# A change to a kernel

A Trainium2 kernel in raw Bass. Each change is traced through the code before it is run; then its result is given, and at the end why.

## The inputs

From the reference program:

~~~python
kernel_name = 'mk_pixart_seq_d2_seqx_r8_73e909'
~~~

The reference program's inputs, by name, type and shape:

~~~text
x: float32 [2, 512, 128]
ctx_1024: float32 [2, 77, 128]
cond_1024: float32 [2, 128]
L0_xcond_ln1_g: float32 [128]
L0_xcond_ln1_b: float32 [128]
L0_xcond_aff1_w: float32 [128, 256]
L0_xcond_aff1_b: float32 [256]
L0_xcond_ln2_g: float32 [128]
L0_xcond_ln2_b: float32 [128]
L0_xcond_aff2_w: float32 [128, 256]
L0_xcond_aff2_b: float32 [256]
L0_xcond_sa_qw: float32 [128, 128]
L0_xcond_sa_qb: float32 [128]
L0_xcond_sa_kw: float32 [128, 128]
L0_xcond_sa_kb: float32 [128]
L0_xcond_sa_vw: float32 [128, 128]
L0_xcond_sa_vb: float32 [128]
L0_xcond_sa_ow: float32 [128, 128]
L0_xcond_sa_ob: float32 [128]
L0_xcond_ca_qw: float32 [128, 128]
L0_xcond_ca_qb: float32 [128]
L0_xcond_ca_kw: float32 [128, 128]
L0_xcond_ca_kb: float32 [128]
L0_xcond_ca_vw: float32 [128, 128]
L0_xcond_ca_vb: float32 [128]
L0_xcond_ca_ow: float32 [128, 128]
L0_xcond_ca_ob: float32 [128]
L0_xcond_ffn_w1: float32 [128, 512]
L0_xcond_ffn_b1: float32 [512]
L0_xcond_ffn_w2: float32 [512, 128]
L0_xcond_ffn_b2: float32 [128]
L1_xcond_ln_gamma: float32 [128]
L1_xcond_ln_beta: float32 [128]
L1_xcond_Wq: float32 [128, 128]
L1_xcond_Wk: float32 [128, 128]
L1_xcond_Wv: float32 [128, 128]
L1_xcond_router_W: float32 [384, 3]
L1_xcond_router_b: float32 [3]
L1_xcond_e_w1: float32 [3, 384, 256]
L1_xcond_e_b1: float32 [3, 256]
L1_xcond_e_w2: float32 [3, 256, 128]
L1_xcond_e_b2: float32 [3, 128]
L1_xcond_gate_w1: float32 [384, 128]
L1_xcond_gate_b1: float32 [128]
L1_xcond_gate_w2: float32 [128, 128]
L1_xcond_gate_b2: float32 [128]
L1_xcond_out_w: float32 [128, 128]
L1_xcond_out_b: float32 [128]
~~~

## The kernel

This version passes the check below. Parts that the changes do not touch are left out, as marked.

~~~python
from contextlib import ExitStack
import concourse.bass as bass
from concourse import mybir
F32 = mybir.dt.float32
BF16 = mybir.dt.bfloat16
ALU = mybir.AluOpType
ACT = mybir.ActivationFunctionType
AX = mybir.AxisListType
B, L, D = 2, 512, 128
H, DH = 16, 8
LC = 77
DFF = 512
P = 128
QT = L // P
E, RH = 3, 256
RC = RH // P
NE = E * RC + 1
NF = DFF // P
EPS = 1e-5
SCALE = 1.0 / (DH ** 0.5)
SCALE1 = D ** -0.5
HEADS = 4
GROUPS = H // HEADS
PARTS = 3
Q_RUNS = [(0, 0, 3), (3, 1, 2), (5, 2, 1)]
K_RUNS = [(5, None, 1), (3, None, 2), (0, None, 3)]
STACK_DMAS = 16 * 3
STRIP_DMAS = 16 * 2
STACK = 6 * DH
STRIP = 64
VECTORS = [("ln1_g", 1), ("ln1_b", 1), ("aff1_b", 2), ("ln2_g", 1), ("ln2_b", 1), ("aff2_b", 2),
           ("sa_qb", 1), ("sa_kb", 1), ("sa_vb", 1), ("sa_ob", 1), ("ca_qb", 1), ("ca_kb", 1),
           ("ca_vb", 1), ("ca_ob", 1), ("ffn_b1", DFF // P), ("ffn_b2", 1), ("ln_gamma", 1),
           ("ln_beta", 1), ("e_b1", E * RC), ("gate_b1", 1), ("gate_b2", 1), ("out_b", 1),
           ("cond", B)]
EARLY = [("vec", sum(n for _, n in VECTORS)), ("aff1_w", 2 * D), ("sa_qw", D), ("sa_kw", D),
         ("sa_vw", D)]
LATE = [("ctxT", B * LC), ("ca_kw", D), ("ca_vw", D), ("Wk", D), ("WqT", D), ("Wv", D),
        ("sa_ow", D), ("ca_qw", D), ("ca_ow", D), ("aff2_w", 2 * D), ("ffn_w1", DFF),
        ("ffn_w2", DFF), ("router_W", 3 * E), ("e_w1", 3 * E * RH), ("e_w2", E * RC * D),
        ("gate_w1", 3 * D), ("gate_w2", D), ("out_w", D)]
def places(fields):
    at, out = 0, {}
    for name, n in fields:
        out[name] = at
        at += n
    return out, at
VEC_AT, _ = places(VECTORS)
EARLY_AT, EARLY_N = places(EARLY)
LATE_AT, LATE_N = places(LATE)
SELF, CROSS = 0, 1
TWO_ONES = 1 + 0x3F80 / 2 ** 23
EVENTS = (4 * QT, 4)
OPENING = 6
WARM = 8
NORM_OPEN = 3
ROUND = ("M", 0, 1, "M", "V", "M", 2, "M", 3)
WITH_V = ROUND.index("V")
RING = GROUPS
HIDDEN_RING = (3, 6)
def plan():
    steps = []
    units = [(kind, b, g) for kind in (SELF, CROSS) for b in range(B) for g in range(GROUPS)]
    rounds = [(u, kt) for u in units for kt in range(QT if u[0] == SELF else 1)]
    todo = [(u, e) for u in units for e in range(EVENTS[u[0]])]
    due = {}
    reach = 2 * GROUPS
    def maxima(last_unit):
        if todo and units.index(todo[0][0]) < last_unit:
            u, e = todo.pop(0)
            steps.append(("maxima", u, e))
            if e == EVENTS[u[0]] - 1:
                steps.append(("split",) + u)
    def put(n, place, step):
        due.setdefault((n, place), []).append(step)
    def flush(warms):
        for where in sorted(due):
            for step in due[where]:
                if step[0] in ("natural", "turn", "project"):
                    steps.append(("open", warms))
                if step[0] != "reach":
                    steps.append(step)
        due.clear()
        steps.append(("open", warms))
# ... lines 85 to 90 left out
    for n, (unit, kt) in enumerate(rounds):
        kind, b, g = unit
        at = units.index(unit)
        last = kt == (QT if kind == SELF else 1) - 1
        if unit == (CROSS, 1, 0):
            steps.append(("values",) + rounds[n - 1] + (n - 1,))
            flush(NORM_OPEN)
            few = EVENTS[CROSS] // 2
            for step in (("norm", 0, 0), ("norm_back", 0, 0)):
                steps.append(step)
                for _ in range(2 * few):
                    maxima(len(units))
                    steps.append(("open", NORM_OPEN if step[0] == "norm" else 1))
            for k in range(2 * GROUPS - 4):
                for _ in range(few):
# ... lines 106 to 115 left out
                put(n + c // 2, WITH_V - 1 + 2 * (c % 2), ("ffn2", 0, c))
            put(n + 2, 0, ("norm", 1, 0))
            put(n + 3, len(ROUND) - 1, ("norm_back", 1, 0))
        if kind == SELF and kt == 2 and units[at + 1][0] == SELF:
            put(n, WITH_V + 1, ("mrows",) + units[at + 1])
        if unit == (SELF, 1, GROUPS - 1):
            put(n, WITH_V + 1, ("mrows", CROSS, 0, kt))
        if last and g % 2 == 1:
            r = g // 2
            put(n + 1, WITH_V + 1, ("gather", kind, b, r))
            put(n + 2, 0, ("natural", kind, b, r))
            put(n + 2, 1, ("normalise", kind, b, r))
            if r == 1:
                put(n + 2, WITH_V + 2, ("turn", kind, b))
                put(n + 3, WITH_V - 1, ("project", kind, b))
                put(n + 3, WITH_V, ("residual", kind, b))
                if kind == SELF:
                    put(n + 3, len(ROUND) - 1, ("queries", b))
                    put(n + 4, 1, ("rests", b))
                    put(n + 5, len(ROUND) - 1, ("reach", (3 + b) * GROUPS))
        for place, token in enumerate(ROUND):
            for step in due.pop((n, place), []):
                if step[0] == "reach":
                    reach = step[1]
                else:
                    steps.append(step)
            if token == "M":
                maxima(reach)
            elif token == "V" and n and unit != (CROSS, 1, 0):
                steps.append(("values",) + rounds[n - 1] + (n - 1,))
            elif token == "V":
                if n == 0:
                    steps.extend([("warm",)] * 2)
            else:
                steps.append(("scores", unit, kt, n, token))
                steps.append(("exps", unit, kt, n, token))
    steps += [("values",) + rounds[-1] + (len(rounds) - 1,), ("gather", CROSS, 1, 1)]
    steps += [("context", 0), ("natural", CROSS, 1, 1), ("hidden_x", 0, 0), ("normalise", CROSS, 1, 1)]
    steps += [("turn", CROSS, 1), ("hidden_x", 0, 1), ("context_probs", 0), ("project", CROSS, 1), ("residual", CROSS, 1)]
    steps += [("context_value", 0), ("norm", 0, 1)]
    steps += [("hidden_ev", 0, 0), ("router", 0), ("hidden_ev", 0, 1)]
    steps += hidden(0, 2, 3)
    steps += [("norm_back", 0, 1), ("router_probs", 0)]
    steps += hidden(0, 3, NE)
    steps += [("ffn1", 1, c) for c in range(NF)] + [("spread", 0)]
    steps += [("ffn2", 1, c) for c in range(NF)] + [("combine", 0, 0), ("norm", 1, 1)]
    steps += [("combine", 0, c) for c in range(1, 5)] + [("norm_back", 1, 1)]
    steps += [("combine", 0, c) for c in range(5, E * RC)] + [("context", 1), ("routed", 0), ("out", 0)]
    steps += [("hidden_x", 1, c) for c in range(3)] + [("context_probs", 1)]
    steps += [("hidden_x", 1, 3), ("context_value", 1), ("hidden_x", 1, 4), ("hidden_x", 1, 5)]
    steps += [("hidden_ev", 1, 0), ("router", 1)] + [("hidden_ev", 1, c) for c in range(1, 4)]
    steps += [("router_probs", 1), ("hidden_ev", 1, 4), ("hidden_ev", 1, 5)] + hidden(1, 6, NE)
    steps += [("spread", 1)] + [("combine", 1, c) for c in range(E * RC)] + [("routed", 1), ("out", 1)]
    return steps
def hidden(b, first, end):
    return [(half, b, c) for c in range(first, end) for half in ("hidden_x", "hidden_ev")]
def counts(steps):
    seen, out = {}, []
    for s in steps:
        k = s[0]
        out.append(seen.get(k, 0))
        seen[k] = out[-1] + 1
    return out
def block_program(nc, x_nat, x_T, early, late, router_b, e_b2, out_T):
    steps = plan()
    nth = counts(steps)
    TURNS = {"mrows": "mT_out", "natural": "o_out", "turn": "oT_out", "project": "x_out",
             "queries": "rest_qx"}
    bank_reader, before = [], None
    for st, n in zip(steps, nth):
        bank_reader.append(before)
        if st[0] in TURNS:
            before = (TURNS[st[0]], n + 1)
    event_at, ev = {}, 0
    for s in steps:
        if s[0] == "maxima":
            event_at[s[1:]] = ev
            ev += 1
    norm_nth = {s[1:]: nth[i] for i, s in enumerate(steps) if s[0] == "norm"}
    residual_nth = {s[1:]: nth[i] for i, s in enumerate(steps) if s[0] == "residual"}
    ROUNDS = sum(s[0] == "scores" for s in steps) // HEADS
    CROSS_1 = ROUNDS - GROUPS
    split_nth = {s[1:]: nth[i] for i, s in enumerate(steps) if s[0] == "split"}
    mrows_nth = {s[1:]: nth[i] for i, s in enumerate(steps) if s[0] == "mrows"}
    queries_nth = {s[1]: nth[i] for i, s in enumerate(steps) if s[0] == "queries"}
    with ExitStack() as ctx:
        def sb(name, shape, dt=F32):
            return ctx.enter_context(nc.sbuf_tensor(name, shape, dt))
        def psum(name, shape, dt=F32):
            return ctx.enter_context(nc.psum_tensor(name, shape, dt))
        def sem(name):
            return ctx.enter_context(nc.semaphore(name))
        xn = sb("xn", [P, B * QT, D])
        xT = sb("xT", [P, B, L])
        w_early = sb("w_early", [P, EARLY_N])
        w_late = sb("w_late", [P, LATE_N])
        rb_row = sb("rb_row", [1, E])
        b2_rows = sb("b2_rows", [E, D])
        ident = sb("ident", [P, P])
        ident16 = sb("ident16", [P, P], BF16)
        ones_row = sb("ones_row", [1, P])
        pick = sb("pick", [E, E, P])
        half = sb("half", [P, B * QT])
        unread = sb("unread", [P, B * QT])
# ... lines 220 to 227 left out
        QS = sb("QS", [P, B, H // 2, L], BF16)
        KS = sb("KS", [P, B, H // 2, L], BF16)
        QX = sb("QX", [P, B, H // 2, L], BF16)
        KX = sb("KX", [P, H // 2, B * LC], BF16)
# ... lines 232 to 235 left out
        VS = sb("VS", [P, B * QT, H, 32])
        VX = sb("VX", [LC, B, H, 32])
        PT = sb("PT", [P, 2, HEADS, L])
        negm = sb("negm", [P, RING, QT, 2, 2])
        mrest = sb("mrest", [P, RING, QT, 2, 2])
        mpart = sb("mpart", [P, RING, QT, 2, PARTS, 2], BF16)
        mT = sb("mT", [PARTS * HEADS, 2, L], BF16)
        U = sb("U", [P, 2, L])
        rden = sb("rden", [P, 2, QT, 8])
        O = sb("O", [P, QT, D])
        OT = sb("OT", [P, L])
        csa = sb("csa", [P, 2])
        kT1 = sb("kT1", [P, B * LC])
        kfold = sb("kfold", [P, B * LC])
        v1 = sb("v1", [LC, B, D])
        hbias = sb("hbias", [P, E * RC + 1, B])
        rbias = sb("rbias", [P, B, E])
        hT = VS[:, :, :, :].rearrange("p (b a) h c -> p b (a h c)", b=B).rearrange("p b (f t) -> p b f t", t=L)
        s1 = sb("s1", [P, B, QT, LC])
        mx1 = sb("mx1", [P, B, QT])
        sum1 = sb("sum1", [P, B, QT])
        rec1 = sb("rec1", [P, B, QT])
        p1T = sb("p1T", [LC, B, L])
        evT = sb("evT", [P, B, L])
        lg = sb("lg", [P, B, QT, E])
        rmx = sb("rmx", [P, B, QT])
        rsum = sb("rsum", [P, B, QT])
        rrec = sb("rrec", [P, B, QT])
        prT = sb("prT", [E, B, L])
        eh = sb("eh", [P, B, E * RC + 1, L])
        rtT = PT[:, 0, 0:2, :]
        gT = PT[:, 0, 2:4, :]
        dT = PT[:, 1, 0:2, :]
        S = psum("S", [P, 3, 512])
        ST = psum("ST", [P, 3, 512])
        UP = psum("UP", [P, 512])
        MB = psum("MB", [P, 512])
        MB16 = MB[:, :].bitcast(BF16)
        def bank(b, i):
            n = 4 * b + i
            if n < 4:
                return ST[:, n, :] if n < 3 else S[:, 2, :]
            return [S[:, 0, :], S[:, 1, :], UP[:, :], MB[:, :]][n - 4]
        def mlp_bank(b, c):
            return S[:, c % 2, :] if b == 0 else bank(b, c)
        def mlp_out_bank(b):
            return S[:, 0, :] if b == 0 else bank(b, 3)
        def norm_bank(site, b, i):
            return S[:, i, :] if (site, b) == (1, 0) else bank(b, i)
        def hidden_bank(b, c):
            if b == 0:
                return bank(0, c % HIDDEN_RING[0])
            return [bank(1, 0), bank(1, 1), bank(0, 2), bank(0, 3), bank(0, 0), bank(0, 1)][c % HIDDEN_RING[1]]
        scr_q = nc.dram_tensor("scr_q", [2 * B, 6, P, L], BF16, kind="Internal").ap()
        scr_k = nc.dram_tensor("scr_k", [B, 6, P, L], BF16, kind="Internal").ap()
        scr_kx = nc.dram_tensor("scr_kx", [6, P, B * LC], BF16, kind="Internal").ap()
        def ve(name, i=0, n=1):
            at = EARLY_AT["vec"] + VEC_AT[name] + i
            return w_early[:, at:at + n]
        def we(name, i=0, n=D):
            at = EARLY_AT[name] + i * D
            return w_early[:, at:at + n]
        def wl(name, i=0, n=D):
            at = LATE_AT[name] + i * D
            return w_late[:, at:at + n]
        names = """ld_x ld_early ld_xT ld_late ld_small consts ones_set zeros_set
            aff_ready aff_out stats_out rstd_in rstd_out bn_out normed_out normT_ready xnT_out0 xnT_out1
            q_ready k_ready v_ready q1_out k1_out v_out q2_out k2_out rest_q rest_k q3_out k3_out
            stack_q0 stack_q1 stack_k0 stack_k1 stack_qx0 stack_qx1 stack_kx strips_0 strips_1 strips_qx0 strips_qx1
            ctx_ready ctx_v_ready kx1_out kx_rest kx2_out kx3_out strips_kx vx_out kT1_out v1_out
            mod_step kfold_out small_ready small_out
            s_ready max_out mp1 mp2 mparts mrows_ready mT_out mrows_in0 mrows_in1
            st_ready exp_out u_ready u_out nat_ready rden_out o_out turn_ready oT_out
            proj_ready x_out qx_ready qx1_out rest_qx qx2_out qx3_out
            n_ready n_stats n_aggr n_var n_rstd n_normed nT_ready nT_out0 nT_out1
            f_ready f_out f2_ready x3_out l_s_ready l_max l_sub l_exp l_sum l_rec l_p l_pT l_pT_out
            l_ev l_ev_out r_ready r_lg r_mx r_sub r_exp r_sum r_rec r_p r_pT r_pT_out
            e_ready e_out pb_ready e_scaled e2_ready rt_out g2_ready g_out d_ready d_out y_out
            stored""".split()
        s = {n: sem(n) for n in names}
        block = ctx.enter_context(nc.Block())
        @block.sync
        def _(sp):
            sp.dma_start(xn[:, :, :], x_nat).then_inc(s["ld_x"], 16)
            sp.dma_start(w_early[:, :], early).then_inc(s["ld_early"], 16)
            sp.dma_start(w_late[:, :], late).then_inc(s["ld_late"], 16)
            sp.dma_start(xT[:, :, :], x_T).then_inc(s["ld_xT"], 16)
            sp.dma_start(rb_row[:, :], router_b).then_inc(s["ld_small"], 16)
            sp.dma_start(b2_rows[:, :], e_b2).then_inc(s["ld_small"], 16)
            def stack(scr, dense, runs, done, parts, n):
                for at, first, times in runs:
                    if first is None:
                        sp.wait_ge(s[parts[times - 1]], n)
                        src = dense[:, 0:times, :]
                    else:
                        sp.wait_ge(s[parts[first]], n)
                        src = dense[:, first:first + 1, :].to_broadcast([P, times, dense.shape[2]])
                    sp.dma_start(scr[at:at + times].rearrange("i p t -> p i t"), src).then_inc(done, 16)
            def strips(dst, scr, done):
                for q in range(2):
                    sp.dma_start(dst[STRIP * q:STRIP * q + STACK].rearrange("p k t -> p (k t)"),
                                 scr[:, 64 * q:64 * q + 64, :].rearrange("i (d k) t -> i d (k t)", d=DH)
                                 ).then_inc(done, 16)
            for b in range(B):
                stack(scr_q[b], part[:, 0, :, :], Q_RUNS, s[f"stack_q{b}"], ("q1_out", "q2_out", "q3_out"), b + 1)
# ... lines 341 to 351 left out
            for i, step in enumerate(steps):
                if step[0] == "mrows":
                    kind, b, g = step[1:]
                    n = nth[i]
                    sp.wait_ge(s["mT_out"], n + 1)
                    dst = QS if kind == SELF else QX
                    for q in range(2):
                        row = STRIP * q + STACK
# ... lines 360 to 372 left out
        def _(pool):
            g = nc.gpsimd
            g.memset(ident[:, :], 0.0).then_inc(s["zeros_set"], 1)
            g.memset(ident16[:, :], 0.0).then_inc(s["zeros_set"], 1)
            g.memset(pick[:, :, :], 0.0).then_inc(s["zeros_set"], 1)
            g.memset(half[:, :], -0.5).then_inc(s["zeros_set"], 1)
            g.memset(ones_row[:, :], 1.0).then_inc(s["consts"], 1)
            pool.wait_ge(s["zeros_set"], 4)
            for t in (ident, ident16):
                g.affine_select(out=t[:, :], in_=t[:, :], compare_op=ALU.not_equal, fill=1.0, base=0,
                                pattern=[[-1, P]], channel_multiplier=1).then_inc(s["consts"], 1)
            g.affine_select(out=pick[:, :, :], in_=pick[:, :, :], compare_op=ALU.not_equal, fill=1.0,
                            base=0, pattern=[[-1, E], [0, P]], channel_multiplier=1).then_inc(s["consts"], 1)
            for t in (KS[:, :, :, :], KX[:, :, :]):
# ... lines 387 to 417 left out
        def _(pe):
# ... lines 419 to 433 left out
            for b in range(B):
                pe.wait_ge(s[f"xnT_out{b}"], 1)
                mm(ST[:, 2 * b, :] if b else S[:, 0, :], we("sa_qw"), xnT[:, b, :], start=True, stop=True).then_inc(s["q_ready"], 1)
                mm(S[:, 1 + b, :], we("sa_kw"), xnT[:, b, :], start=True, stop=True).then_inc(s["k_ready"], 1)
                if b:
# ... lines 439 to 460 left out
            at += 2
            for c in range(E * RC + 1):
                w = e_w1(wl, c, 2)
                mm(ST[:, 1, at + B * c:at + B * c + B], w, cond, start=True, stop=True)
            at += B * (E * RC + 1)
            pe.wait_ge(s["ld_small"], 32)
            for b in range(B):
# ... lines 468 to 471 left out
            def maxima(unit, e):
# ... lines 473 to 478 left out
                if kind == SELF:
                    pe.wait_ge(s[f"strips_{b}"], 2 * STRIP_DMAS)
                else:
                    pe.wait_ge(s[f"strips_qx{b}"], STRIP_DMAS)
                    pe.wait_ge(s["strips_kx"], STRIP_DMAS)
# ... lines 484 to 489 left out
                if kind == SELF:
                    i, jj = e // 4, e // 2 % 2
                    last = mm(S[:, n % 3, :], QS[r, b, 2 * g + jj, i * P:(i + 1) * P],
                              KS[r, b, 2 * g + jj, :], start=True, stop=True)
                else:
                    for t in range(2):
                        for jj in range(2):
# ... lines 497 to 501 left out
            def scores(unit, kt, n, j):
# ... lines 503 to 514 left out
                if kind == SELF:
                    mm(ST[:, k % 3, :], KS[r, b, block, kt * P:(kt + 1) * P], QS[r, b, block, :],
                       start=True, stop=True).then_inc(s["st_ready"], 1)
                else:
                    mm(ST[0:LC, k % 3, :], KX[r, block, b * LC:(b + 1) * LC], QX[r, b, block, :],
                       start=True, stop=True).then_inc(s["st_ready"], 1)
            def values(unit, kt, n):
                kind, b, g = unit
                nk = QT if kind == SELF else 1
                first = g % 2 == 0 and kt == 0
                final = g % 2 == 1 and kt == nk - 1
                w = (kind * B + b) * 2 + g // 2
                if first:
                    if w:
                        pe.wait_ge(s["u_out"], w)
                    else:
                        pe.wait_ge(s["v_out"], 2 * B)
                    if kind == CROSS:
                        pe.wait_ge(s["vx_out"], 2)
                pe.wait_ge(s["exp_out"], HEADS * (n + 1))
                for j in range(HEADS):
                    h = HEADS * g + j
                    if kind == SELF:
                        last = mm(UP[32 * j:32 * j + 32, :], VS[:, b * QT + kt, h, :], PT[:, n % 2, j, :],
                                  start=first, stop=final)
                    else:
                        last = mm(UP[32 * j:32 * j + 32, :], VX[:, b, h, :], PT[0:LC, n % 2, j, :],
                                  start=first, stop=final)
                last.then_inc(s["u_ready"], 1)
            for i, step in enumerate(steps):
# ... lines 545 to 583 left out
                elif kind == "project":
                    pe.wait_ge(s["oT_out"], nth[i] + 1)
                    mm(MB[:, :], wl("sa_ow" if step[1] == SELF else "ca_ow"), OT[:, :], start=True, stop=True).then_inc(s["proj_ready"], 1)
                elif kind == "queries":
                    b = step[1]
                    pe.wait_ge(s["x_out"], b + 1)
                    mm(MB[:, :], wl("ca_qw"), xT[:, b, :], start=True, stop=True).then_inc(s["qx_ready"], 1)
                elif kind == "norm":
                    site, b = step[1:]
                    if site == 0:
                        pe.wait_ge(s["x_out"], residual_nth[CROSS, b] + 1)
                        if b == 0:
                            pe.wait_ge(s["exp_out"], HEADS * CROSS_1)
                        else:
                            pe.wait_ge(s["nT_out0"], 2)
                    else:
                        pe.wait_ge(s["x3_out"], b + 1)
                    for t in range(QT):
# ... lines 602 to 618 left out
                elif kind == "ffn2":
                    b, c = step[1:]
                    pe.wait_ge(s["f_out"], NF * (b + 1) if c == 0 else NF * b + c + 1)
                    last = mm(mlp_out_bank(b), wl("ffn_w2", c), hT[:, b, c, :], start=(c == 0), stop=(c == NF - 1))
                    if c == NF - 1:
                        last.then_inc(s["f2_ready"], 1)
                elif kind == "context":
                    b = step[1]
                    pe.wait_ge(s[f"nT_out{b}"], 2)
                    if b == 0:
                        pe.wait_ge(s["exp_out"], HEADS * ROUNDS)
                    for t in range(QT):
                        last = mm(bank(b, 2)[:, t * LC:(t + 1) * LC], xnT[:, b, t * P:(t + 1) * P],
                                  kfold[:, b * LC:(b + 1) * LC], start=True, stop=True)
                    last.then_inc(s["l_s_ready"], 1)
                elif kind == "context_probs":
                    b = step[1]
                    pe.wait_ge(s["l_p"], b + 1)
                    for t in range(QT):
                        last = nc.tensor.transpose(bank(b, 3)[0:LC, t * P:(t + 1) * P], s1[:, b, t, :], ident[:, :])
                    last.then_inc(s["l_pT"], 1)
                elif kind == "context_value":
                    b = step[1]
                    pe.wait_ge(s["l_pT_out"], b + 1)
                    mm(bank(b, 2), v1[:, b, :], p1T[:, b, :], start=True, stop=True).then_inc(s["l_ev"], 1)
                elif kind == "router":
                    b = step[1]
                    pe.wait_ge(s["l_ev_out"], b + 1)
                    for t in range(QT):
                        o = bank(b, 3)[:, t * E:(t + 1) * E]
                        mm(o, xnT[:, b, t * P:(t + 1) * P], router_w(w_late, 0), start=True, stop=False)
                        last = mm(o, evT[:, b, t * P:(t + 1) * P], router_w(w_late, 1), start=False, stop=True)
                    last.then_inc(s["r_ready"], 1)
                elif kind == "hidden_x":
                    b, c = step[1:]
                    if c >= HIDDEN_RING[b]:
                        pe.wait_ge(s["e_out"], b * NE + c - HIDDEN_RING[b] + 1)
                    elif b == 1 and c == 3:
                        pe.wait_ge(s["rt_out"], 1)
                    elif b == 1 and c == 4:
                        pe.wait_ge(s["g_out"], 1)
                    elif b == 1 and c == 5:
                        pe.wait_ge(s["d_out"], 1)
                    mm(hidden_bank(b, c), e_w1(wl, c, 0), xnT[:, b, :], start=True, stop=False)
                elif kind == "hidden_ev":
                    b, c = step[1:]
                    pe.wait_ge(s["l_ev_out"], b + 1)
                    mm(hidden_bank(b, c), e_w1(wl, c, 1), evT[:, b, :], start=False, stop=True).then_inc(s["e_ready"], 1)
                elif kind == "router_probs":
                    b = step[1]
                    pe.wait_ge(s["r_p"], b + 1)
                    for t in range(QT):
                        last = nc.tensor.transpose(bank(b, 3)[0:E, t * P:(t + 1) * P], lg[:, b, t, :], ident[:, :])
                    last.then_inc(s["r_pT"], 1)
                elif kind == "spread":
                    b = step[1]
                    pe.wait_ge(s["e_out"], (b + 1) * NE)
                    pe.wait_ge(s["r_pT_out"], b + 1)
                    for e in range(E):
                        mm(bank(b, e), pick[:, e, :], prT[:, b, :], start=True, stop=True).then_inc(s["pb_ready"], 1)
                    mm(bank(b, 3), b2_rows[:, :], prT[:, b, :], start=True, stop=False)
                elif kind == "combine":
                    b, c = step[1:]
                    pe.wait_ge(s["e_scaled"], b * E * RC + c + 1)
                    last = mm(bank(b, 3), wl("e_w2", c), eh[:, b, c, :], start=False, stop=(c == E * RC - 1))
                    if c == E * RC - 1:
                        last.then_inc(s["e2_ready"], 1)
                elif kind == "out":
                    b = step[1]
                    mm(bank(b, 0), wl("gate_w2"), eh[:, b, E * RC, :], start=True, stop=True).then_inc(s["g2_ready"], 1)
                    pe.wait_ge(s["rt_out"], b + 1)
                    mm(bank(b, 1), wl("out_w"), rtT[:, b, :], start=True, stop=True).then_inc(s["d_ready"], 1)
        @block.scalar
        def _(act):
            a = nc.scalar.activation
            def first_part(ps, bias, dense, out_sem):
                a(dense, ps, ACT.Identity, bias=bias).then_inc(out_sem, 1)
            act.wait_ge(s["consts"], 4)
            a(unread[:, :], half[:, :], ACT.Identity)
            act.wait_ge(s["ld_early"], 16)
            act.wait_ge(s["aff_out"], 1)
            act.wait_ge(s["normT_ready"], 1)
            a(xnT[:, 0, :], ST[:, 0, :], ACT.Identity, bias=lnB[:, 0, 0:1], scale=lnA[:, 0, 0:1]).then_inc(s["xnT_out0"], 1)
            def values_out(b):
                act.wait_ge(s["v_ready"], b + 1)
                act.wait_ge(s["ones_set"], 8)
                dst = VS[:, b * QT:(b + 1) * QT, :, :].rearrange("p a (r s j) c -> p (a r) s j c", s=2, j=HEADS)
                src = UP[:, :].rearrange("p (ar s j d) -> p ar s j d", s=2, j=HEADS, d=DH)
                for sl in range(2):
                    nc.scalar.copy(dst[:, :, sl, :, 16 * sl:16 * sl + DH], src[:, :, sl, :, :]).then_inc(s["v_out"], 1)
            act.wait_ge(s["q_ready"], 1)
            first_part(S[:, 0, :], ve("sa_qb"), part[:, 0, 0, :], s["q1_out"])
            act.wait_ge(s["k_ready"], 1)
            first_part(S[:, 1, :], ve("sa_kb"), part[:, 1, 0, :], s["k1_out"])
            values_out(0)
            values_out(1)
            act.wait_ge(s["ctx_ready"], 1)
            nc.scalar.copy(kT1[:, :], MB[:, B * LC:2 * B * LC]).then_inc(s["kT1_out"], 1)
            first_part(MB[:, 0:B * LC], ve("ca_kb"), partx[:, 0, :], s["kx1_out"])
            act.wait_ge(s["ctx_v_ready"], 1)
            dst = VX[:, :, :, :].rearrange("p a (r s j) c -> p (a r) s j c", s=2, j=HEADS)
            src = ST[0:LC, 0, 0:B * D].rearrange("p (ar s j d) -> p ar s j d", s=2, j=HEADS, d=DH)
            for sl in range(2):
                nc.scalar.copy(dst[:, :, sl, :, 16 * sl:16 * sl + DH], src[:, :, sl, :, :]).then_inc(s["vx_out"], 1)
            nc.scalar.copy(v1[:, :, :], ST[0:LC, 0, B * D:2 * B * D].rearrange("p (b d) -> p b d", b=B)).then_inc(s["v1_out"], 1)
            act.wait_ge(s["stack_q0"], STACK_DMAS)
            first_part(ST[:, 2, :], ve("sa_qb"), part[:, 0, 0, :], s["q1_out"])
            act.wait_ge(s["stack_k0"], STACK_DMAS)
            first_part(S[:, 2, :], ve("sa_kb"), part[:, 1, 0, :], s["k1_out"])
            for i, step in enumerate(steps):
                kind = step[0]
                if kind == "exps":
                    unit, kt, n, j = step[1:]
                    rows = P if unit[0] == SELF else LC
                    if n >= 2 and j == 0:
                        act.wait_ge(s["u_ready"], n - 1)
                    k = HEADS * n + j
                    act.wait_ge(s["st_ready"], k + 1)
                    a(PT[0:rows, n % 2, j, :], ST[0:rows, k % 3, :], ACT.Exp, scale=SCALE).then_inc(s["exp_out"], 1)
                elif kind == "mrows":
                    n = nth[i]
# ... lines 740 to 755 left out
                elif kind == "queries":
                    b = step[1]
                    act.wait_ge(s["qx_ready"], b + 1)
                    act.wait_ge(s["stack_qx0"] if b else s["stack_q1"], STACK_DMAS)
                    first_part(MB[:, :], ve("ca_qb"), part[:, 0, 0, :], s["qx1_out"])
                elif kind == "norm_back":
                    site, b = step[1:]
                    act.wait_ge(s["nT_ready"], norm_nth[site, b] + 1)
                    if site == 0:
                        scale, bias = lnA[:, 1, b:b + 1], lnB[:, 1, b:b + 1]
                    else:
                        scale, bias = ve("ln_gamma"), ve("ln_beta")
                    a(xnT[:, b, :], norm_bank(site, b, 1), ACT.Identity, bias=bias, scale=scale).then_inc(s[f"nT_out{b}"], 1)
# ... lines 769 to 776 left out
                elif kind == "context_probs":
                    b = step[1]
                    act.wait_ge(s["l_pT"], b + 1)
                    nc.scalar.copy(p1T[:, b, :], bank(b, 3)[0:LC, :]).then_inc(s["l_pT_out"], 1)
                elif kind == "context_value":
                    b = step[1]
                    act.wait_ge(s["l_ev"], b + 1)
                    nc.scalar.copy(evT[:, b, :], bank(b, 2)).then_inc(s["l_ev_out"], 1)
                elif kind == "router":
                    b = step[1]
                    act.wait_ge(s["r_sub"], b + 1)
                    a(lg[:, b, :, :], lg[:, b, :, :], ACT.Exp).then_inc(s["r_exp"], 1)
                elif kind == "hidden_ev":
                    b, c = step[1:]
                    act.wait_ge(s["e_ready"], nth[i] + 1)
                    a(eh[:, b, c, :], hidden_bank(b, c), ACT.Silu, bias=hbias[:, c, b:b + 1]).then_inc(s["e_out"], 1)
                elif kind == "out":
                    b = step[1]
                    act.wait_ge(s["g2_ready"], b + 1)
                    a(gT[:, b, :], bank(b, 0), ACT.Sigmoid, bias=ve("gate_b2")).then_inc(s["g_out"], 1)
        @block.vector
        def _(dve):
# ... lines 799 to 811 left out
            for t in range(B * QT):
                v.tensor_scalar(normed[:, t, :], xn[:, t, :], mv[:, t, 0:1], rstd[:, t:t + 1],
                                ALU.subtract, ALU.mult).then_inc(s["normed_out"], 1)
            dve.wait_ge(s["normT_ready"], 2)
            dve.wait_ge(s["aff_out"], 1)
            v.tensor_scalar(xnT[:, 1, :], ST[:, 1, :], lnA[:, 0, 1:2], lnB[:, 0, 1:2], ALU.mult, ALU.add).then_inc(s["xnT_out1"], 1)
            def later_parts(ps, bias, dense, rem, n, outs):
                first, r, second, third = [s[x] for x in outs]
                dve.wait_ge(first, n)
                v.scalar_tensor_tensor(rem, ps, bias, dense[:, 0, :], ALU.add, ALU.subtract).then_inc(r, 1)
                dve.wait_ge(r, n)
                v.tensor_copy(dense[:, 1, :], rem).then_inc(second, 1)
                dve.wait_ge(second, n)
                v.tensor_tensor(dense[:, 2, :], rem, dense[:, 1, :], ALU.subtract).then_inc(third, 1)
            Q_OUTS = ("q1_out", "rest_q", "q2_out", "q3_out")
            K_OUTS = ("k1_out", "rest_k", "k2_out", "k3_out")
# ... lines 828 to 841 left out
            for b in range(B):
                hp = ST[:, 1, at:at + B * NE].rearrange("p (c b) -> p c b", b=B)
                v.tensor_tensor(hbias[:, 0:NE - 1, b], hp[:, 0:NE - 1, b], ve("e_b1", 0, NE - 1), ALU.add)
                v.tensor_tensor(hbias[:, NE - 1:NE, b], hp[:, NE - 1:NE, b], ve("gate_b1"), ALU.add)
            at += B * NE
            v.tensor_copy(rbias[:, :, :], ST[:, 1, at:at + B * E].rearrange("p (b e) -> p b e", b=B)).then_inc(s["small_out"], 1)
            for i, step in enumerate(steps):
                kind = step[0]
                if kind == "maxima":
# ... lines 851 to 854 left out
                    if k == SELF:
                        v.tensor_reduce(negm[:, slot, e // 4, e % 2, e // 2 % 2:e // 2 % 2 + 1], S[:, n % 3, :], AX.X,
                                        ALU.max, negate=True).then_inc(s["max_out"], 1)
                    else:
                        c = 2 * (e // 2)
                        v.tensor_reduce(negm[:, slot, c:c + 2, e % 2, :],
                                        S[:, n % 3, 0:4 * LC].rearrange("p (t jj k) -> p t jj k", t=2, jj=2), AX.X,
                                        ALU.max, negate=True).then_inc(s["max_out"], 1)
                elif kind == "normalise":
# ... lines 864 to 871 left out
                    for sl in range(2):
                        o = O[:, :, :].rearrange("p t (r s j d) -> p t r s j d", r=2, s=2, j=HEADS)[:, :, r, sl, :, :]
                        rd = rden[:, n % 2, :, :].rearrange("p t (j s) -> p t j s", s=2)[:, :, :, sl]
                        last = v.tensor_tensor(o, t4[:, :, :, sl, 0:DH],
                                               rd.unsqueeze(3).to_broadcast([P, QT, HEADS, DH]), ALU.mult)
                    last.then_inc(s["o_out"], 1)
                elif kind == "residual":
# ... lines 879 to 901 left out
                elif kind == "norm_back":
                    site, b = step[1:]
                    dve.wait_ge(s["n_rstd"], norm_nth[site, b] + 1)
                    for t in range(QT):
                        k = b * QT + t
                        last = v.tensor_scalar(normed[:, k, :], norm_bank(site, b, 0)[:, t * P:(t + 1) * P], mv[:, k, 0:1],
                                               rstd[:, k:k + 1], ALU.subtract, ALU.mult)
                    last.then_inc(s["n_normed"], 1)
                elif kind == "ffn2" and step[2] == NF - 1:
                    b = step[1]
                    dve.wait_ge(s["f2_ready"], b + 1)
                    v.scalar_tensor_tensor(xT[:, b, :], mlp_out_bank(b), ve("ffn_b2"), xT[:, b, :], ALU.add, ALU.add).then_inc(s["x3_out"], 1)
                elif kind == "context":
                    b = step[1]
                    sc = bank(b, 2)[:, 0:QT * LC].rearrange("p (t k) -> p t k", t=QT)
                    dve.wait_ge(s["l_s_ready"], b + 1)
                    v.tensor_reduce(mx1[:, b, :], sc, AX.X, ALU.max).then_inc(s["l_max"], 1)
                    dve.wait_ge(s["l_max"], b + 1)
                    v.tensor_tensor(s1[:, b, :, :], sc, mx1[:, b, :].unsqueeze(2).to_broadcast([P, QT, LC]), ALU.subtract).then_inc(s["l_sub"], 1)
                elif kind == "context_probs":
                    b = step[1]
                    dve.wait_ge(s["l_exp"], b + 1)
                    v.tensor_reduce(sum1[:, b, :], s1[:, b, :, :], AX.X, ALU.add).then_inc(s["l_sum"], 1)
                    dve.wait_ge(s["l_sum"], b + 1)
                    v.reciprocal(rec1[:, b, :], sum1[:, b, :]).then_inc(s["l_rec"], 1)
                    dve.wait_ge(s["l_rec"], b + 1)
                    v.tensor_tensor(s1[:, b, :, :], s1[:, b, :, :], rec1[:, b, :].unsqueeze(2).to_broadcast([P, QT, LC]), ALU.mult).then_inc(s["l_p"], 1)
                elif kind == "router":
                    b = step[1]
                    dve.wait_ge(s["r_ready"], b + 1)
                    v.tensor_tensor(lg[:, b, :, :], bank(b, 3)[:, 0:QT * E].rearrange("p (t e) -> p t e", t=QT),
                                    rbias[:, b, :].unsqueeze(1).to_broadcast([P, QT, E]), ALU.add).then_inc(s["r_lg"], 1)
                    dve.wait_ge(s["r_lg"], b + 1)
                    v.tensor_reduce(rmx[:, b, :], lg[:, b, :, :], AX.X, ALU.max).then_inc(s["r_mx"], 1)
                    dve.wait_ge(s["r_mx"], b + 1)
                    v.tensor_tensor(lg[:, b, :, :], lg[:, b, :, :], rmx[:, b, :].unsqueeze(2).to_broadcast([P, QT, E]), ALU.subtract).then_inc(s["r_sub"], 1)
                elif kind == "router_probs":
                    b = step[1]
                    dve.wait_ge(s["r_exp"], b + 1)
                    v.tensor_reduce(rsum[:, b, :], lg[:, b, :, :], AX.X, ALU.add).then_inc(s["r_sum"], 1)
                    dve.wait_ge(s["r_sum"], b + 1)
                    v.reciprocal(rrec[:, b, :], rsum[:, b, :]).then_inc(s["r_rec"], 1)
                    dve.wait_ge(s["r_rec"], b + 1)
                    v.tensor_tensor(lg[:, b, :, :], lg[:, b, :, :], rrec[:, b, :].unsqueeze(2).to_broadcast([P, QT, E]), ALU.mult).then_inc(s["r_p"], 1)
                    dve.wait_ge(s["r_pT"], b + 1)
                    v.tensor_copy(prT[:, b, :], bank(b, 3)[0:E, :]).then_inc(s["r_pT_out"], 1)
                elif kind == "spread":
                    b = step[1]
                    for e in range(E):
                        dve.wait_ge(s["pb_ready"], b * E + e + 1)
                        for c in range(RC):
                            k = e * RC + c
                            v.tensor_tensor(eh[:, b, k, :], eh[:, b, k, :], bank(b, e), ALU.mult).then_inc(s["e_scaled"], 1)
                elif kind == "routed":
                    b = step[1]
                    dve.wait_ge(s["e2_ready"], b + 1)
                    v.tensor_copy(rtT[:, b, :], bank(b, 3)).then_inc(s["rt_out"], 1)
                elif kind == "out":
                    b = step[1]
                    dve.wait_ge(s["d_ready"], b + 1)
                    dve.wait_ge(s["g_out"], b + 1)
                    v.scalar_tensor_tensor(dT[:, b, :], bank(b, 1), ve("out_b"), gT[:, b, :], ALU.add, ALU.mult).then_inc(s["d_out"], 1)
                    dve.wait_ge(s["d_out"], b + 1)
                    v.tensor_tensor(dT[:, b, :], dT[:, b, :], xT[:, b, :], ALU.add).then_inc(s["y_out"], 1)
def e_w1(wl, c, part):
    if c == E * RC:
        return wl("gate_w1", part)
    return wl("e_w1", (part * E + c // RC) * RC + c % RC)
def router_w(w_late, part):
    at = LATE_AT["router_W"] + part * E
    return w_late[:, at:at + E]
def last_round(steps, gather):
    _, kind, b, r = gather
    return max(s[3] for s in steps if s[0] == "values" and s[1] == (kind, b, 2 * r + 1))
def modulation(dve, v, s, aff, lnA, lnB, ps, ve, site, bias, g, bb, out_sem):
    for i in range(2):
        last = v.tensor_scalar(aff[:, site, i, :], ps[:, B * i:B * i + B], ve(bias, i), None, ALU.add)
    last.then_inc(s["mod_step"], 1)
    dve.wait_ge(s["mod_step"], 2 * site + 1)
    v.tensor_scalar(lnA[:, site, :], aff[:, site, 0, :], ve(g), None, ALU.mult)
    v.tensor_scalar(lnB[:, site, :], aff[:, site, 0, :], ve(bb), None, ALU.mult).then_inc(s["mod_step"], 1)
    dve.wait_ge(s["mod_step"], 2 * site + 2)
    v.tensor_tensor(lnB[:, site, :], lnB[:, site, :], aff[:, site, 1, :], ALU.add).then_inc(out_sem, 1)
def kernel(**inputs):
    import numpy as np
    import concourse.bacc as bacc
    from concourse.bass_utils import run_bass_kernel_spmd as run
    a = {k.replace("L0_xcond_", "").replace("L1_xcond_", ""): np.asarray(v) for k, v in inputs.items()}
    dense = np.arange(D).reshape(2, H // 2, DH).transpose(0, 2, 1).reshape(-1)
    for k in ("sa_q", "sa_k", "ca_q", "ca_k"):
        a[k + "w"], a[k + "b"] = a[k + "w"][:, dense], a[k + "b"][dense]
    order = np.array([8 * q + 2 * g + jj for g in range(GROUPS) for jj in range(2) for q in range(2)])
    order = (order[:, None] * DH + np.arange(DH)).reshape(-1)
    for k in ("sa", "ca"):
        a[k + "_vw"], a[k + "_vb"], a[k + "_ow"] = a[k + "_vw"][:, order], a[k + "_vb"][order], a[k + "_ow"][order]
    def wide(w):
        n = w.shape[0] // P
        return w.reshape(n, P, -1).transpose(1, 0, 2).reshape(P, -1)
    vec = np.concatenate([(a["cond_1024"] if n == "cond" else a[n]).reshape(k, P).T for n, k in VECTORS], axis=1)
    late = dict(a, ctxT=a["ctx_1024"].reshape(B * LC, D).T, WqT=a["Wq"].T, ffn_w2=wide(a["ffn_w2"]),
                router_W=wide(a["router_W"]), gate_w1=wide(a["gate_w1"]),
                e_w1=a["e_w1"].reshape(E, 3, P, RH).transpose(2, 1, 0, 3).reshape(P, -1),
                e_w2=wide(a["e_w2"].reshape(E * RH, D)))
    feeds = {
        "x_nat": a["x"].reshape(B * QT, P, D).transpose(1, 0, 2),
        "x_T": a["x"].transpose(2, 0, 1),
        "early": np.concatenate([vec if n == "vec" else a[n] for n, _ in EARLY], axis=1),
        "late": np.concatenate([late[n] for n, _ in LATE], axis=1),
        "router_b": a["router_b"].reshape(1, E),
# ... lines 1011 to 1014 left out
    args = [nc.dram_tensor(k, v.shape, mybir.dt.from_np(v.dtype), kind="ExternalInput").ap() for k, v in feeds.items()]
    out = nc.dram_tensor("out_T", (B, D, L), F32, kind="ExternalOutput").ap()
    block_program(nc, *args, out)
    got = run(nc, [feeds], core_ids=[0]).results[0]["out_T"]
    return np.ascontiguousarray(got.transpose(0, 2, 1))
~~~

## The check

Each version is built for the chip and then run in the instruction-level simulator with its race detector on. The run must end, and the outputs must be finite and agree with the reference within bounds. A version can fail by a data race, a semaphore race, a deadlock, NaN or inf, wrong values, a read of memory that it has not written, or a refusal by the build. The simulator fills memory that was never written with NaN and refuses most reads of bytes that still belong to an earlier tile. The race detector takes semaphore waits and drains, with what follows from them, as order. Queue order serves between TensorE's matmuls and transposes, except in the row-tile case below; on another engine it does not order a compute instruction's write after an earlier compute instruction's read, whatever the distance. It also counts as data races, when nothing orders them, two engines on one PSUM bank and 32-partition quadrant, reads included; two matmuls from different row tiles of one tiling mode into one bank and quadrant; and two Pool instructions in which different Q7 cores both read or both write the same 16 partitions, the cores being counted from each operand's start partition. A wait on an engine's compute instruction covers its earlier compute instructions. Most reads of SBUF or PSUM bytes last written under another tensor's name are refused, padding included.

## Change 1, to the kernel above

~~~diff
--- before.py
+++ after.py
@@ -164,8 +164,9 @@
     steps += [("hidden_x", 1, c) for c in range(3)] + [("context_probs", 1)]
     steps += [("hidden_x", 1, 3), ("context_value", 1), ("hidden_x", 1, 4), ("hidden_x", 1, 5)]
     steps += [("hidden_ev", 1, 0), ("router", 1)] + [("hidden_ev", 1, c) for c in range(1, 4)]
-    steps += [("router_probs", 1), ("hidden_ev", 1, 4), ("hidden_ev", 1, 5)] + hidden(1, 6, NE)
-    steps += [("spread", 1)] + [("combine", 1, c) for c in range(E * RC)] + [("routed", 1), ("out", 1)]
+    steps += [("router_probs", 1), ("hidden_ev", 1, 4), ("hidden_ev", 1, 5), ("hidden_x", 1, 6)]
+    steps += [("spread", 1), ("hidden_ev", 1, 6)]
+    steps += [("combine", 1, c) for c in range(E * RC)] + [("routed", 1), ("out", 1)]
     return steps
 def hidden(b, first, end):
     return [(half, b, c) for c in range(first, end) for half in ("hidden_x", "hidden_ev")]
@@ -286,6 +287,8 @@
             if b == 0:
                 return bank(0, c % HIDDEN_RING[0])
             return [bank(1, 0), bank(1, 1), bank(0, 2), bank(0, 3), bank(0, 0), bank(0, 1)][c % HIDDEN_RING[1]]
+        def spread_bank(b, e):
+            return bank(0, e) if b == 0 else [bank(1, 2), bank(1, 1), bank(0, 2)][e]
         scr_q = nc.dram_tensor("scr_q", [2 * B, 6, P, L], BF16, kind="Internal").ap()
         scr_k = nc.dram_tensor("scr_k", [B, 6, P, L], BF16, kind="Internal").ap()
         scr_kx = nc.dram_tensor("scr_kx", [6, P, B * LC], BF16, kind="Internal").ap()
@@ -672,10 +675,10 @@
                     last.then_inc(s["r_pT"], 1)
                 elif kind == "spread":
                     b = step[1]
-                    pe.wait_ge(s["e_out"], (b + 1) * NE)
+                    pe.wait_ge(s["e_out"], NE if b == 0 else NE + E)
                     pe.wait_ge(s["r_pT_out"], b + 1)
                     for e in range(E):
-                        mm(bank(b, e), pick[:, e, :], prT[:, b, :], start=True, stop=True).then_inc(s["pb_ready"], 1)
+                        mm(spread_bank(b, e), pick[:, e, :], prT[:, b, :], start=True, stop=True).then_inc(s["pb_ready"], 1)
                     mm(bank(b, 3), b2_rows[:, :], prT[:, b, :], start=True, stop=False)
                 elif kind == "combine":
                     b, c = step[1:]
@@ -685,6 +688,7 @@
                         last.then_inc(s["e2_ready"], 1)
                 elif kind == "out":
                     b = step[1]
+                    pe.wait_ge(s["e_out"], (b + 1) * NE)
                     mm(bank(b, 0), wl("gate_w2"), eh[:, b, E * RC, :], start=True, stop=True).then_inc(s["g2_ready"], 1)
                     pe.wait_ge(s["rt_out"], b + 1)
                     mm(bank(b, 1), wl("out_w"), rtT[:, b, :], start=True, stop=True).then_inc(s["d_ready"], 1)
@@ -951,7 +955,7 @@
                         dve.wait_ge(s["pb_ready"], b * E + e + 1)
                         for c in range(RC):
                             k = e * RC + c
-                            v.tensor_tensor(eh[:, b, k, :], eh[:, b, k, :], bank(b, e), ALU.mult).then_inc(s["e_scaled"], 1)
+                            v.tensor_tensor(eh[:, b, k, :], eh[:, b, k, :], spread_bank(b, e), ALU.mult).then_inc(s["e_scaled"], 1)
                 elif kind == "routed":
                     b = step[1]
                     dve.wait_ge(s["e2_ready"], b + 1)
~~~

### Trace

1. The diff, hunk by hunk.
   - `plan()`: for b = 1, `hidden_x` 6 comes before `spread`, and `hidden_ev` 6 after it.
   - `spread_bank`: new helper; b = 1 gives bank(1,2), bank(1,1), bank(0,2).
   - PE `spread`: the `e_out` threshold goes from (b+1)*NE to NE (b = 0) or NE + E (b = 1). The output bank is now `spread_bank`.
   - PE `out`: a new wait, `e_out` >= (b+1)*NE.
   - DVE `spread`: the PSUM operand is now `spread_bank(b, e)`; `eh` is still multiplied in place.

2. Constants: E = 3, RC = 2, NE = 7. Banks by `bank`: (0,0..2) = ST0, ST1, ST2; (0,3) = S2; (1,0) = S0; (1,1) = S1; (1,2) = UP; (1,3) = MB. `hidden_bank(1, c)` for c = 0..6 gives S0, S1, ST2, S2, ST0, ST1, S0. `spread_bank(1, e)` gives UP, S1, ST2.

3. Does the open group in S0 suffer? `hidden_x` 6 starts it with `start=True`, and `hidden_ev` 6 ends it. Between them PE writes UP, S1, ST2 and MB, never S0. The Trainium skill's PSUM page limits the clearing of written bits to the output's own bank, so the partial sum survives. `hidden_x` 6 waits for `e_out` >= 7+6-6+1 = 8, which is chunk 0 read out of S0. Closed.

4. Are the spread banks free? PE waits for `e_out` >= 10, the increments of b = 1 chunks 0, 1 and 2. S1 (chunk 1) and ST2 (chunk 2) have been read. UP last held `context_value`, copied by ACT with `l_ev_out`; `hidden_ev` waited for `l_ev_out` >= 2. The earlier DVE reads of UP precede the `l_p` chain. MB held the router probabilities, and `r_pT_out` >= 2 covers the DVE copy. Closed.

5. Counters. `hidden_ev` still runs in order 0..6, so `nth[i] + 1` gives 8..14 on ACT, matching PE's `e_ready` increments. `e_out` 10 needs only chunks 0 to 2, which PE issued before `spread`. There is no cycle. In `out`, 14 comes after `hidden_ev` 6 on both queues; for b = 0 the value 7 is already met. Each semaphore touched keeps a single incrementing engine.

6. Is `out` safe? gate_w2 writes S0 and reads `eh[:, 1, 6, :]`; `e_out` >= 14 covers both the bank and the bytes. out_w writes S1, last read by DVE at e = 1. `rt_out` >= 2 comes from a later DVE instruction, and a wait covers earlier ones. Closed.

7. Who orders ACT's `eh` writes before DVE's reads? ACT writes `a(eh[:, b, c, :], hidden_bank(b, c), ACT.Silu, ...).then_inc(s["e_out"], 1)`. DVE runs `dve.wait_ge(s["pb_ready"], b * E + e + 1)` and then `v.tensor_tensor(eh[:, b, k, :], eh[:, b, k, :], spread_bank(b, e), ALU.mult)`, with k = e*RC + c.
   - e = 0: `pb_ready` >= 4, k = 0, 1. These need `e_out` 8 and 9; PE had 10. Ordered.
   - e = 1: `pb_ready` >= 5, k = 2, 3. k = 2 needs 10, ordered. k = 3 needs 11.
   - e = 2: `pb_ready` >= 6, k = 4, 5. These need 12 and 13.

8. Could another chain cover k = 3..5? PE's three spread matmuls have no further `e_out` wait between them. They follow `hidden_ev` 3, 4 and 5 on PE, but that orders only the matmuls feeding ACT, not ACT's Silu writes. `hidden_x` 6 supplies only 8. DVE's own waits on ACT in the tail are `l_exp`, `g_out` 1 and `r_exp` 2. The last is incremented in ACT's `router` step, after chunk 0 and before chunks 1 to 3. `r_pT_out` is DVE's own increment. The old threshold of 14 carried the ordering for all six chunks through `pb_ready`, and DVE has no direct `e_out` wait. Nothing orders chunks 3, 4 and 5.

9. Would timing hide it? ACT probably stays ahead, since DVE does three multiplies before k = 3, so values may well be right. For this pair the detector counts order from waits and drains, not timing. The pair is an ACT write and a DVE read and write of `eh[:, 1, 3, :]`, and similarly 4 and 5. If DVE did run first it would read bytes never written, but that depends on the schedule.

10. Later readers: `combine` waits for `e_scaled`, a DVE count, so it inherits the gap for ACT's write. Left-out parts of `kernel`, `maxima`, `plan` and `scores` do not enter: the ACT branch for `hidden_ev` and the DVE branch for `spread` are printed.

11. Weighing: bank reuse, counts and the split accumulation all close. The lowered `e_out` threshold leaves SBUF `eh` chunks 3 to 5 of b = 1 unordered between ACT and DVE on every schedule. The forecast is a data race, first at k = 3.

Verdict before the run: it fails with a data race (chance of passing: 3 in 100).

### Result

The version failed with a data race.

~~~text
RaceCondition: Single-core race (core 0)
READ(eh) without proper synchronization with prior op WRITE(eh) which is Activation instruction #237, but this READ is only synchronized with Activation instructions through #236.
Prior Instruction I-2736 : ACT Activation wait:S[e_ready]>=11 out=[dt.float32@eh_set+5120:[[7168, 128], [1, 512]]] in=[dt.float32@S_set+1024:[[1536, 128], [1, 512]], dt.float32@hbias_set+7:[[14, 128], [1, 1]], 1, 0] func=ActivationFunctionType.Silu  update:S[e_out]++1
Current Instruction I-3365 : DVE TensorTensor out=[dt.float32@eh_set+5120:[[7168, 128], [1, 512]]] in=[dt.float32@eh_set+5120:[[7168, 128], [1, 512]], dt.float32@S_set+512:[[1536, 128], [1, 512]]] op=AluOpType.mult  update:S[e_scaled]++1
~~~

## Trying a fix

Steps 7 and 8 found this. `e_ready` >= 11 and offset 5120 = 3584 + 3*512 identify b = 1, k = 3; PE's threshold of 10 reaches only #236, chunk 2. A DVE wait per chunk supplies the missing edges while PE's early spread stays.

~~~diff
--- before.py
+++ after.py
@@ -956,4 +956,5 @@
                         for c in range(RC):
                             k = e * RC + c
+                            dve.wait_ge(s["e_out"], b * NE + k + 1)
                             v.tensor_tensor(eh[:, b, k, :], eh[:, b, k, :], spread_bank(b, e), ALU.mult).then_inc(s["e_scaled"], 1)
                 elif kind == "routed":
~~~

For k = 3, 4, 5 DVE now waits for `e_out` 11, 12, 13, exactly ACT's Silu of that chunk. PE issues all of those hidden matmuls before `spread`, so no cycle arises. For b = 0 the counts are already met. ACT alone increments `e_out`, in order, so a later increment is no semaphore race. `combine` inherits the order through `e_scaled`. The remaining risk is a fault in bank reuse that the first race hid. Chance of passing: 93 in 100.

The patched version passed the check.

The run confirms that the check passes with the early spread, its new banks and the split `hidden_x` 6 and `hidden_ev` 6 kept; the patched version was not run on a chip. The patch cures the fault. Its waits add no order for b = 0 or for k = 0 to 2, which `pb_ready` already covers. It gives up only multiplies ahead of their own Silu. Rising `e_out` waits before PE's three spread matmuls would also do.

## Why change 1 failed

Of ACT's work, an increment of `pb_ready` carries to DVE only what PE had itself waited for. Before the change that was 14, so every `eh` chunk of b = 1 was written before the first multiply.

The check takes order from semaphore waits and what follows from them. The Trainium skill's architecture overview agrees: engines run independently, and unsynchronised access to the same memory is a real hazard. A chip has no order here either. Nothing guarantees that ACT stays ahead; the change was not run on a chip.

The trace in hindsight. The forecast was right. Step 7 decided it by comparing `e_out` 10 with the 11, 12 and 13 that k = 3, 4 and 5 need. Step 8 ruled out the other chains.

The patched version, which keeps the split group and the new banks, passed, and that supports steps 3 to 6 in the simulator. Step 9's guess that ACT stays ahead is not settled by any run. No verdict rested on left-out lines.

To carry over. When a wait on one engine is lowered or removed, list every engine that relied on it through a later semaphore. Check the count that each of its accesses needs against what the new threshold and its other waits still give it.
